# A change to a kernel

A Trainium2 kernel in Tile. Each change is traced through the code before it is run; then its result is given, and at the end why.

## The inputs

From the reference program:

~~~python
kernel_name = 'mk_adj_seq_d2_adj_256_1d97db'
~~~

The reference program's inputs, by name, type and shape:

~~~text
x: float32 [64, 256, 256]
adj: int32 [64, 256, 256]
L0_gnn_Wq: float32 [256, 256]
L0_gnn_bq: float32 [256]
L0_gnn_Wk: float32 [256, 256]
L0_gnn_bk: float32 [256]
L0_gnn_Wv: float32 [4, 256, 256]
L0_gnn_bv: float32 [4, 256]
L0_gnn_Wo: float32 [256, 256]
L0_gnn_bo: float32 [256]
L0_gnn_W1: float32 [256, 1024]
L0_gnn_b1: float32 [1024]
L0_gnn_W2: float32 [1024, 256]
L0_gnn_b2: float32 [256]
L0_gnn_g1: float32 [256]
L0_gnn_beta1: float32 [256]
L0_gnn_g2: float32 [256]
L0_gnn_beta2: float32 [256]
L1_gnn_W1: float32 [256, 256]
L1_gnn_a1: float32 [512, 1]
L1_gnn_W2: float32 [256, 256]
L1_gnn_a2: float32 [512, 1]
L1_gnn_w_ff1: float32 [256, 1024]
L1_gnn_b_ff1: float32 [1024]
L1_gnn_w_ff2: float32 [1024, 256]
L1_gnn_b_ff2: float32 [256]
L1_gnn_g_ln1: float32 [256]
L1_gnn_b_ln1: float32 [256]
L1_gnn_g_ln2: float32 [256]
L1_gnn_b_ln2: float32 [256]
~~~

## The kernel

This version passes the check below.

~~~python
import math
from contextlib import ExitStack
import concourse.bass as bass
import concourse.tile as tile
from concourse import mybir
from concourse.masks import make_identity
from concourse._compat import with_exitstack
F32 = mybir.dt.float32
I32 = mybir.dt.int32
U8 = mybir.dt.uint8
BF16 = mybir.dt.bfloat16
AF = mybir.ActivationFunctionType
ALU = mybir.AluOpType
AX = mybir.AxisListType
P = 128
EPS = 1e-5
ALPHA = 0.2
NEG = -9000000000000000.0
def _row(ap, n):
    return bass.AP(tensor=ap.tensor, offset=ap.offset, ap=[[0, P], [1, n]])
def _col(ap, n):
    return bass.AP(tensor=ap.tensor, offset=ap.offset, ap=[[1, P], [P, n // P]])
@with_exitstack
def kernel_body(
    ctx: ExitStack,
    tc: tile.TileContext,
    x, adj,
    Wq, bq, Wk, bk, Wv, bv, Wo, bo, W1, b1, W2, b2, g1, beta1, g2, beta2,
    gW1, ga1, gW2, ga2, w_ff1, b_ff1, w_ff2, b_ff2, g_ln1, b_ln1, g_ln2, b_ln2,
    out,
):
    nc = tc.nc
    B, N, D = x.shape
    R = Wv.shape[0]
    FF = W1.shape[1]
    H = 8
    DH = D // H
    KD = D // P
    KF = FF // P
    C = N // P
    HQ = P // DH
    EX = D + 4
    PERIOD = 60.0
    assert (N, D, R, FF, DH, C, HQ) == (256, 256, 4, 1024, 32, 2, 4)
    const = ctx.enter_context(tc.tile_pool(name="const", bufs=1))
    fp = ctx.enter_context(tc.tile_pool(name="front", bufs=2))
    ap = ctx.enter_context(tc.tile_pool(name="attn", bufs=2))
    bp = ctx.enter_context(tc.tile_pool(name="dense", bufs=2))
    small = ctx.enter_context(tc.tile_pool(name="small", bufs=6))
    ps_mm = ctx.enter_context(tc.tile_pool(name="ps_mm", bufs=3, space=bass.MemoryType.PSUM))
    ps_s = ctx.enter_context(tc.tile_pool(name="ps_s", bufs=1, space=bass.MemoryType.PSUM))
    ps_o = ctx.enter_context(tc.tile_pool(name="ps_o", bufs=1, space=bass.MemoryType.PSUM))
    def mm_tile(shape, name, dt=F32):
        return ps_mm.tile(shape, dt, tag="mm", name=name)
    def bc(t, shape):
        return t[:, None, :].to_broadcast(shape)
    ident = const.tile([P, P], F32, name="ident")
    make_identity(nc, ident)
    ident_h = const.tile([P, P], BF16, name="ident_h")
    nc.vector.tensor_copy(ident_h, ident)
    nhalf = const.tile([P, 2], F32, name="nhalf")
    nc.vector.memset(nhalf, -0.5)
    negc = const.tile([P, 1], F32, name="negc")
    nc.vector.memset(negc, NEG)
    def weight(w, name):
        k, n = w.shape[0] // P, w.shape[1]
        t = const.tile([P, k, n], F32, name=name)
        nc.scalar.dma_start(t, w.rearrange("(k p) n -> p k n", p=P))
        return t
    def rowvec(v, n, name):
        t = const.tile([P, n], F32, name=name)
        nc.scalar.dma_start(t, _row(v, n))
        return t
    def colvec(v, n, name):
        t = const.tile([P, n // P], F32, name=name)
        nc.scalar.dma_start(t, _col(v, n))
        return t
    def load_front(g):
        xin = fp.tile([P, C, D], F32, tag="xin", name=f"xin{g}")
        nc.sync.dma_start(xin, x[g].rearrange("(c p) d -> p c d", p=P))
        adi = fp.tile([P, C, N], I32, tag="adi", name=f"adi{g}")
        nc.sync.dma_start(adi, adj[g].rearrange("(c p) d -> p c d", p=P))
        return xin, adi
    loaded = {0: load_front(0)}
    wq, wk = weight(Wq, "wq"), weight(Wk, "wk")
    bq_c, bk_c = colvec(bq, D, "bq_c"), colvec(bk, D, "bk_c")
    scale = 1.0 / math.sqrt(DH)
    bqs_c = const.tile([P, KD], F32, name="bqs_c")
    nc.vector.tensor_scalar(bqs_c, bq_c, scale, None, op0=ALU.mult)
    wv = const.tile([P, KD, KD, R, P], F32, name="wv")
    for k in range(KD):
        for m in range(KD):
            nc.scalar.dma_start(
                wv[:, k, m], Wv[:, k * P:(k + 1) * P, m * P:(m + 1) * P].rearrange("r p n -> p r n"))
    bv_r = const.tile([P, KD, R, P], F32, name="bv_r")
    for m in range(KD):
        nc.scalar.dma_start(
            bv_r[:, m], bass.AP(tensor=bv.tensor, offset=bv.offset + m * P, ap=[[0, P], [D, R], [1, P]]))
    wo, bo_r = weight(Wo, "wo"), rowvec(bo, D, "bo_r")
    g1_r, be1_r = rowvec(g1, D, "g1_r"), rowvec(beta1, D, "be1_r")
    w1, b1_c = weight(W1, "w1"), colvec(b1, FF, "b1_c")
    w2, b2_r = weight(W2, "w2"), rowvec(b2, D, "b2_r")
    g2_r, be2_r = rowvec(g2, D, "g2_r"), rowvec(beta2, D, "be2_r")
    gw1 = bp.tile([P, KD, D], F32, tag="sT", name="gw1", bufs=3)
    nc.scalar.dma_start(gw1, gW1.rearrange("(k p) n -> p k n", p=P))
    gx = const.tile([P, KD, EX], F32, name="gx")
    nc.scalar.dma_start(gx[:, :, :D], gW2.rearrange("(k p) n -> p k n", p=P))
    a2c = const.tile([P, KD, 2], F32, name="a2c")
    for a, t, first in ((ga2, a2c, 0), (ga1, gx, D + 2)):
        for i, half in enumerate((1, 0)):
            nc.scalar.dma_start(
                t[:, :, first + i:first + i + 1],
                bass.AP(tensor=a.tensor, offset=a.offset + half * D, ap=[[1, P], [P, KD], [1, 1]]),
            )
    gext = const.tile([P, KD, EX], F32, name="gext")
    gl1_r, bl1_r = rowvec(g_ln1, D, "gl1_r"), rowvec(b_ln1, D, "bl1_r")
    f1, bf1_c = weight(w_ff1, "f1"), colvec(b_ff1, FF, "bf1_c")
    f2, bf2_r = weight(w_ff2, "f2"), rowvec(b_ff2, D, "bf2_r")
    gl2_r, bl2_r = rowvec(g_ln2, D, "gl2_r"), rowvec(b_ln2, D, "bl2_r")
    def gat_weights():
        def transposed(w, name):
            pt = mm_tile([P, KD, D], f"{name}_ps")
            for k in range(KD):
                for f in range(KD):
                    nc.tensor.transpose(pt[:, f, k * P:(k + 1) * P], w[:, k, f * P:(f + 1) * P], ident)
            t = bp.tile([P, KD, D], F32, tag="sT", name=name, bufs=3)
            nc.vector.tensor_copy(t, pt)
            return t
        w2T = transposed(gx, "gw2T")
        pu = mm_tile([P, KD, 2], "gu_ps")
        for k in range(KD):
            for f in range(KD):
                nc.tensor.matmul(pu[:, k, :], w2T[:, f, k * P:(k + 1) * P], a2c[:, f, :],
                                 start=(f == 0), stop=(f == KD - 1))
        nc.vector.tensor_copy(gx[:, :, D:D + 2], pu)
        w1T = transposed(gw1, "gw1T")
        for k in range(KD):
            p = mm_tile([P, EX], f"gext_ps{k}")
            for f in range(KD):
                nc.tensor.matmul(p, w1T[:, f, k * P:(k + 1) * P], gx[:, f, :],
                                 start=(f == 0), stop=(f == KD - 1))
            nc.vector.tensor_copy(gext[:, k, :], p)
    plan = []
    def at(t, f, *args):
        plan.append((t, len(plan), f, args))
    def by_feature(src, name, pool, tag, bufs):
        t = pool.tile([P, KD, N], F32, tag=tag, name=name, bufs=bufs)
        p = mm_tile([P, KD, N], f"{name}_ps")
        for k in range(KD):
            for c in range(C):
                nc.tensor.transpose(p[:, k, c * P:(c + 1) * P], src[:, c, k * P:(k + 1) * P], ident)
        nc.scalar.copy(t, p)
        return t
    class Norm:
        def __init__(self, gain, shift, name):
            self.gain, self.shift, self.name = gain, shift, name
        def stats(self, y):
            self.y, name = y, self.name
            st = small.tile([P, C, 6], F32, tag="st", name=f"st_{name}")
            self.mv = small.tile([P, C, 2], F32, tag="mv", name=f"mv_{name}")
            for c in range(C):
                nc.vector.bn_stats(st[:, c, :], y[:, c, :])
                nc.vector.bn_aggr(self.mv[:, c, :], st[:, c, :])
            self.ve = small.tile([P, C], F32, tag="ve", name=f"ve_{name}")
            nc.vector.tensor_scalar(self.ve, self.mv[:, :, 1], EPS, None, op0=ALU.add)
        def root(self):
            self.rs = small.tile([P, C], F32, tag="rs", name=f"rs_{self.name}")
            nc.gpsimd.tensor_tensor(self.rs, self.ve, nhalf, ALU.pow)
        def apply(self):
            for c in range(C):
                yc = self.y[:, c, :]
                nc.vector.scalar_tensor_tensor(yc, yc, self.mv[:, c, 0:1], self.gain,
                                               op0=ALU.subtract, op1=ALU.mult)
                nc.vector.scalar_tensor_tensor(yc, yc, self.rs[:, c:c + 1], self.shift,
                                               op0=ALU.mult, op1=ALU.add)
    class Ffn:
        def __init__(self, wa, ba, func, wb, row, name):
            self.wa, self.ba, self.func, self.wb, self.row, self.name = wa, ba, func, wb, row, name
        def begin(self, src):
            self.sT = by_feature(src, f"{self.name}_T", bp, "sT", 3)
            self.r = bp.tile([P, C, D], F32, tag="res", name=f"{self.name}_res", bufs=4)
            nc.gpsimd.tensor_tensor(self.r, src, bc(self.row, [P, C, D]), ALU.add)
        def up(self, f0):
            if f0 == 0:
                self.h = bp.tile([P, KF, N], F32, tag="ff", name=f"{self.name}_h")
            p = mm_tile([P, 2, N], f"{self.name}_ps{f0}")
            for f in range(f0, f0 + 2):
                for k in range(KD):
                    nc.tensor.matmul(p[:, f - f0, :], self.wa[:, k, f * P:(f + 1) * P], self.sT[:, k, :],
                                     start=(k == 0), stop=(k == KD - 1))
            for f in range(f0, f0 + 2):
                nc.scalar.activation(self.h[:, f, :], p[:, f - f0, :], self.func, bias=self.ba[:, f:f + 1])
        def down(self, c, f0):
            if (c, f0) == (0, 0):
                self.p = ps_o.tile([P, C, D], F32, tag="po", name=f"{self.name}_po")
            for f in range(f0, f0 + 2):
                nc.tensor.matmul(self.p[:, c, :], self.h[:, f, c * P:(c + 1) * P], self.wb[:, f, :],
                                 start=(f == 0), stop=(f == KF - 1))
        def end(self):
            nc.vector.tensor_tensor(self.r, self.p, self.r, ALU.add)
    class Graph:
        def __init__(self, g):
            self.g = g
        def load(self):
            if self.g not in loaded:
                loaded[self.g] = load_front(self.g)
        def x_by_feature(self):
            xin, adi = loaded.pop(self.g)
            self.adb = fp.tile([P, C, N], BF16, tag="adb", name=f"adb{self.g}")
            nc.gpsimd.tensor_copy(self.adb, adi)
            self.xT = by_feature(xin, f"xT{self.g}", fp, "xT", 2)
        def adj_transposed(self):
            p = mm_tile([P, C, N], f"aT_ps{self.g}", BF16)
            for jc in range(C):
                for ic in range(C):
                    nc.tensor.transpose(p[:, jc, ic * P:(ic + 1) * P],
                                        self.adb[:, ic, jc * P:(jc + 1) * P], ident_h)
            self.adT = fp.tile([P, C, N], BF16, tag="adT", name=f"adT{self.g}")
            nc.scalar.copy(self.adT, p)
        def mask(self, r):
            g = self.g
            if r == 0:
                self.rel = fp.tile([P, R - 1, C, N], U8, tag="rel", name=f"rel{g}", bufs=3)
                self.rel_l = fp.tile([P, C, N], BF16, tag="rell", name=f"rell{g}", bufs=3)
                self.no = fp.tile([P, C, N], U8, tag="no", name=f"no{g}", bufs=4)
            if r == R:
                nc.gpsimd.tensor_scalar(self.no, self.adT, 0.0, None, op0=ALU.is_le)
            else:
                nc.gpsimd.tensor_scalar(self.rel[:, r] if r < R - 1 else self.rel_l, self.adT, float(r), None,
                                        op0=ALU.is_equal)
        def queries_keys(self, m):
            g = self.g
            if m == 0:
                self.qT = fp.tile([P, KD, N], F32, tag="qT", name=f"qT{g}")
                self.kT = fp.tile([P, KD, N], F32, tag="kT", name=f"kT{g}")
            p = mm_tile([P, 2, N], f"qk_ps{g}_{m}")
            for i, w in enumerate((wq, wk)):
                for k in range(KD):
                    nc.tensor.matmul(p[:, i, :], w[:, k, m * P:(m + 1) * P], self.xT[:, k, :],
                                     start=(k == 0), stop=(k == KD - 1))
            for i, (t, s, bias) in enumerate(((self.qT, scale, bqs_c), (self.kT, 1.0, bk_c))):
                nc.scalar.activation(t[:, m, :], p[:, i, :], AF.Identity, bias=bias[:, m:m + 1], scale=s)
        def values(self, m, jc):
            if jc == 0:
                self.v = ap.tile([P, C, R, P], F32, tag="v", name=f"v{self.g}_{m}")
            p = mm_tile([P, R * P], f"v_ps{self.g}_{m}_{jc}")
            for k in range(KD):
                nc.tensor.matmul(p, self.xT[:, k, jc * P:(jc + 1) * P],
                                 wv[:, k, m].rearrange("p r n -> p (r n)"),
                                 start=(k == 0), stop=(k == KD - 1))
            nc.vector.tensor_tensor(self.v[:, jc].rearrange("p r n -> p (r n)"), p,
                                    bv_r[:, m].rearrange("p r n -> p (r n)"), ALU.add)
        def scores(self, m):
            self.s4 = ps_s.tile([P, HQ, C * N], F32, tag="s", name=f"s{self.g}_{m}")
            for ic in range(C):
                for h in range(HQ):
                    hp = slice(h * DH, (h + 1) * DH)
                    nc.tensor.matmul(self.s4[:, h, ic * N:(ic + 1) * N], self.qT[hp, m, ic * P:(ic + 1) * P],
                                     self.kT[hp, m, :], start=True, stop=True)
            self.nmax, self.e, self.den, self.rden, self.es, self.pm, self.pm_l = ([None] * HQ for _ in range(7))
        def maximum(self, m, h):
            self.nmax[h] = small.tile([P, C], F32, tag="nmax", name=f"nmax{self.g}_{m}_{h}")
            nc.vector.tensor_reduce(self.nmax[h], self.s4[:, h].rearrange("p (c n) -> p c n", c=C), AX.X,
                                    ALU.max, negate=True)
        def exponential(self, m, h):
            n = f"{self.g}_{m}_{h}"
            self.e[h] = e = ap.tile([P, C, N], F32, tag="e", name=f"e{n}", bufs=4)
            self.den[h] = small.tile([P, C], F32, tag="den", name=f"den{n}")
            for ic in range(C):
                nc.scalar.activation(e[:, ic, :], self.s4[:, h, ic * N:(ic + 1) * N], AF.Exp,
                                     bias=self.nmax[h][:, ic:ic + 1], accum_out=self.den[h][:, ic:ic + 1])
        def reciprocal(self, m, h):
            self.rden[h] = small.tile([P, C], F32, tag="rden", name=f"rden{self.g}_{m}_{h}")
            nc.vector.reciprocal(self.rden[h], self.den[h])
        def normalise(self, m, h):
            e = self.e[h]
            for ic in range(C):
                nc.gpsimd.tensor_scalar(e[:, ic, :], e[:, ic, :], self.rden[h][:, ic:ic + 1], 1.0,
                                        op0=ALU.mult, op1=ALU.mult)
        def transposed(self, m, h):
            for jc in range(C):
                for ic in range(C):
                    nc.tensor.transpose(self.s4[:, h, jc * N + ic * P:jc * N + (ic + 1) * P],
                                        self.e[h][:, ic, jc * P:(jc + 1) * P], ident)
        def masked(self, m, h):
            n = f"{self.g}_{m}_{h}"
            self.es[h] = ap.tile([P, C * N], F32, tag="es", name=f"es{n}")
            nc.scalar.copy(self.es[h], self.s4[:, h])
            self.pm[h] = ap.tile([P, R - 1, C * N], F32, tag="pm", name=f"pm{n}", bufs=4)
            nc.vector.tensor_tensor(self.pm[h], self.rel.rearrange("p r c n -> p r (c n)"),
                                    bc(self.s4[:, h], [P, R - 1, C * N]), ALU.mult)
        def masked_last(self, m, h):
            self.pm_l[h] = ap.tile([P, C * N], F32, tag="pm3", name=f"pm3{self.g}_{m}_{h}", bufs=4)
            nc.gpsimd.tensor_tensor(self.pm_l[h], self.rel_l.rearrange("p c n -> p (c n)"), self.es[h], ALU.mult)
        def heads_out(self, m, rs):
            if rs[0] == 0:
                self.po = mm_tile([P, N], f"po{self.g}_{m}")
            for r in rs:
                for jc in range(C):
                    js = slice(jc * N, (jc + 1) * N)
                    for h in range(HQ):
                        hp = slice(h * DH, (h + 1) * DH)
                        w = self.pm[h][:, r, js] if r < R - 1 else self.pm_l[h][:, js]
                        nc.tensor.matmul(self.po[hp, :], self.v[:, jc, r, hp], w,
                                         start=(r == 0 and jc == 0), stop=(r == R - 1 and jc == C - 1))
            if rs[-1] == R - 1:
                if m == 0:
                    self.oT = ap.tile([P, KD, N], F32, tag="oT", name=f"oT{self.g}")
                nc.scalar.copy(self.oT[:, m, :], self.po)
        def load_residual(self):
            self.y = bp.tile([P, C, D], F32, tag="y", name=f"y{self.g}")
            nc.sync.dma_start(self.y, x[self.g].rearrange("(c p) d -> p c d", p=P))
        def residual_bias(self):
            nc.gpsimd.tensor_tensor(self.y, self.y, bc(bo_r, [P, C, D]), ALU.add)
        def out_product(self):
            p = mm_tile([P, C, D], f"wo_ps{self.g}")
            for c in range(C):
                for m in range(KD):
                    nc.tensor.matmul(p[:, c, :], self.oT[:, m, c * P:(c + 1) * P], wo[:, m, :],
                                     start=(m == 0), stop=(m == KD - 1))
            nc.vector.tensor_tensor(self.y, p, self.y, ALU.add)
        def gat_first(self):
            self.hT = by_feature(self.ffa.r, f"hT{self.g}", bp, "sT", 3)
        def gat_product(self):
            self.w = bp.tile([P, C, EX], F32, tag="wh", name=f"ga{self.g}_wh", bufs=3)
            for c in range(C):
                p = mm_tile([P, EX], f"ga{self.g}_wps{c}")
                for k in range(KD):
                    nc.tensor.matmul(p, self.hT[:, k, c * P:(c + 1) * P], gext[:, k, :],
                                     start=(k == 0), stop=(k == KD - 1))
                nc.scalar.copy(self.w[:, c, :], p)
        def gat_scores(self, right, left, name):
            w = self.w
            pi = mm_tile([P, N], f"{name}_ips")
            for c in range(C):
                nc.tensor.transpose(pi[:, c * P:(c + 1) * P], w[:, c, left:left + 1].to_broadcast([P, P]), ident)
            self.z = bp.tile([P, C, N], F32, tag="z", name=f"{name}_z", bufs=3)
            for c in range(C):
                nc.scalar.activation(self.z[:, c, :], pi, AF.Identity, bias=w[:, c, right:right + 1])
        def gat_mask(self, name):
            z = self.z
            nc.vector.scalar_tensor_tensor(z, z, ALPHA, z, op0=ALU.mult, op1=ALU.max)
            nc.vector.copy_predicated(z, self.no, negc[:, :, None].to_broadcast([P, C, N]))
            self.gmax = small.tile([P, C], F32, tag="gmax", name=f"{name}_max")
            nc.vector.tensor_reduce(self.gmax, z, AX.X, ALU.max, negate=True)
        def gat_exponential(self, name):
            self.gden = small.tile([P, C], F32, tag="gden", name=f"{name}_den")
            for c in range(C):
                nc.scalar.activation(self.z[:, c, :], self.z[:, c, :], AF.Exp, bias=self.gmax[:, c:c + 1],
                                     accum_out=self.gden[:, c:c + 1])
        def gat_divide(self, left, name):
            rden = small.tile([P, C], F32, tag="grden", name=f"{name}_rden")
            nc.vector.reciprocal(rden, self.gden)
            for c in range(C):
                nc.vector.tensor_scalar(self.w[:, c, :left], self.w[:, c, :left], rden[:, c:c + 1], None,
                                        op0=ALU.mult)
        def gat_second(self):
            wb = bp.tile([P, C, EX], F32, tag="wh", name=f"gb{self.g}_wh", bufs=3)
            for ic in range(C):
                p = mm_tile([P, D + 2], f"h1_ps{self.g}_{ic}")
                for jc in range(C):
                    nc.tensor.matmul(p, self.z[:, jc, ic * P:(ic + 1) * P], self.w[:, jc, :D + 2],
                                     start=(jc == 0), stop=(jc == C - 1))
                nc.scalar.copy(wb[:, ic, :D + 2], p)
            self.w = wb
        def gat_out(self):
            p = mm_tile([P, C, D], f"h2_ps{self.g}")
            for ic in range(C):
                for jc in range(C):
                    nc.tensor.matmul(p[:, ic, :], self.z[:, jc, ic * P:(ic + 1) * P], self.w[:, jc, :D],
                                     start=(jc == 0), stop=(jc == C - 1))
            nc.vector.tensor_tensor(self.ffa.r, p, self.ffa.r, ALU.add)
        def store(self):
            nc.sync.dma_start(out[self.g].rearrange("(c p) d -> p c d", p=P), self.ffb.r)
        def timetable(self):
            g = self.g
            t0 = g * PERIOD
            def to(t, f, *args):
                at(t0 + t, f, *args)
            def norm(t, src, gain, shift, name):
                n = Norm(gain, shift, name)
                to(t, lambda: n.stats(src()))
                to(t + 1.5, n.root)
                to(t + 3.5, n.apply)
            def ffn(t_begin, t, f, src):
                to(t_begin, lambda: f.begin(src()))
                for i in range(KF // 2):
                    to(t + 3.75 * i, f.up, 2 * i)
                for i in range(KF):
                    to(t + 15.0 + 1.875 * i, f.down, i // 4, 2 * (i % 4))
                to(t + 30.0, f.end)
            to(-20.0, self.load)
            to(14.0, self.x_by_feature)
            to(17.0, self.adj_transposed)
            to(20.0, self.queries_keys, 0)
            to(24.0, self.queries_keys, 1)
            for r in range(R + 1):
                to(29.0 + 2.0 * r, self.mask, r)
            for m in range(KD):
                s = 38.0 + 30.0 * m
                to(s, self.scores, m)
                to(s + 2.0, self.values, m, 0)
                to(s + 14.0, self.values, m, 1)
                for h in range(HQ):
                    to(s + 1.5 + 0.9 * h, self.maximum, m, h)
                    to(s + 2.5 + 1.6 * h, self.exponential, m, h)
                    to(s + 4.2 + 1.6 * h, self.reciprocal, m, h)
                    to(s + 4.6 + 1.6 * h, self.normalise, m, h)
                    to(s + 8.0 + 3.0 * h, self.transposed, m, h)
                    to(s + 8.7 + 3.0 * h, self.masked, m, h)
                    to(s + 9.5 + 3.0 * h, self.masked_last, m, h)
                to(s + 22.0, self.heads_out, m, (0, 1))
                to(s + 24.0, self.heads_out, m, (2, 3))
            to(70.0, self.load_residual)
            to(85.0, self.residual_bias)
            to(95.0, self.out_product)
            norm(97.0, lambda: self.y, g1_r, be1_r, f"x1_{g}")
            self.ffa = Ffn(w1, b1_c, AF.Gelu, w2, b2_r, f"ffa{g}")
            ffn(106.0, 109.0, self.ffa, lambda: self.y)
            norm(139.2, lambda: self.ffa.r, g2_r, be2_r, f"x2_{g}")
            to(146.0, self.gat_first)
            to(147.5, self.gat_product)
            for t, left, name in ((150.0, D + 3, f"ga{g}"), (161.0, D + 1, f"gb{g}")):
                to(t, self.gat_scores, left - 1, left, name)
                to(t + 1.3, self.gat_mask, name)
                to(t + 4.0, self.gat_exponential, name)
                to(t + 6.0, self.gat_divide, left - 1 if left == D + 1 else left, name)
            to(158.5, self.gat_second)
            to(170.0, self.gat_out)
            norm(172.0, lambda: self.ffa.r, gl1_r, bl1_r, f"x3_{g}")
            self.ffb = Ffn(f1, bf1_c, AF.Relu, f2, bf2_r, f"ffb{g}")
            ffn(181.0, 199.0, self.ffb, lambda: self.ffa.r)
            norm(229.2, lambda: self.ffb.r, gl2_r, bl2_r, f"o{g}")
            to(234.0, self.store)
    at(2 * PERIOD, gat_weights)
    for g in range(B):
        Graph(g).timetable()
    with tc.manual_schedule():
        for _, _, f, args in sorted(plan, key=lambda p: p[:2]):
            f(*args)
_INS = ["x", "adj"] + ["L0_gnn_" + n for n in (
    "Wq", "bq", "Wk", "bk", "Wv", "bv", "Wo", "bo", "W1", "b1", "W2", "b2",
    "g1", "beta1", "g2", "beta2",
)] + ["L1_gnn_" + n for n in (
    "W1", "a1", "W2", "a2", "w_ff1", "b_ff1", "w_ff2", "b_ff2",
    "g_ln1", "b_ln1", "g_ln2", "b_ln2",
)]
_OUT = (64, 256, 256)
def kernel(**inputs):
    import numpy as _np
    import concourse.bacc as _bacc
    from concourse.bass_utils import run_bass_kernel_spmd as _run
    nc = _bacc.Bacc("TRN2", target_bir_lowering=False, num_devices=1)
    arrays, args = {}, []
    for name in _INS:
        a = _np.ascontiguousarray(inputs[name])
        arrays[f"in_{name}_dram"] = a
        args.append(nc.dram_tensor(f"in_{name}_dram", a.shape, mybir.dt.from_np(a.dtype), kind="ExternalInput").ap())
    args.append(nc.dram_tensor("out_0_dram", _OUT, F32, kind="ExternalOutput").ap())
    with tile.TileContext(nc) as tc:
        kernel_body(tc, *args)
    r = _run(nc, [arrays], core_ids=[0])
    return r.results[0]["out_0_dram"]
~~~

## The check

Each version is built for the chip and then run in the instruction-level simulator with its race detector on. The run must end, and the outputs must be finite and agree with the reference within bounds. A version can fail by a data race, a semaphore race, a deadlock, NaN or inf, wrong values, a read of memory that it has not written, or a refusal by the build. The simulator fills memory that was never written with NaN and refuses most reads of bytes that still belong to an earlier tile. Tile gives a tile its slot at its first write; tiles of one tag take their slots in the order in which the code first writes them, while other ready work may be reordered; a deadlock over slots is found when the kernel is built. The race detector takes semaphore waits and drains, with what follows from them, as order. Queue order serves between TensorE's matmuls and transposes, except in the row-tile case below; on another engine it does not order a compute instruction's write after an earlier compute instruction's read, whatever the distance. It also counts as data races, when nothing orders them, two engines on one PSUM bank and 32-partition quadrant, reads included; two matmuls from different row tiles of one tiling mode into one bank and quadrant; and two Pool instructions in which different Q7 cores both read or both write the same 16 partitions, the cores being counted from each operand's start partition. A wait on an engine's compute instruction covers its earlier compute instructions. Most reads of SBUF or PSUM bytes last written under another tensor's name are refused, padding included.

## Change 1, to the kernel above

~~~diff
--- before.py
+++ after.py
@@ -160,6 +160,7 @@
             self.mv = small.tile([P, C, 2], F32, tag="mv", name=f"mv_{name}")
             for c in range(C):
                 nc.vector.bn_stats(st[:, c, :], y[:, c, :])
+            for c in range(C):
                 nc.vector.bn_aggr(self.mv[:, c, :], st[:, c, :])
             self.ve = small.tile([P, C], F32, tag="ve", name=f"ve_{name}")
             nc.vector.tensor_scalar(self.ve, self.mv[:, :, 1], EPS, None, op0=ALU.add)
@@ -171,6 +172,8 @@
                 yc = self.y[:, c, :]
                 nc.vector.scalar_tensor_tensor(yc, yc, self.mv[:, c, 0:1], self.gain,
                                                op0=ALU.subtract, op1=ALU.mult)
+            for c in range(C):
+                yc = self.y[:, c, :]
                 nc.vector.scalar_tensor_tensor(yc, yc, self.rs[:, c:c + 1], self.shift,
                                                op0=ALU.mult, op1=ALU.add)
     class Ffn:
@@ -251,23 +254,23 @@
             nc.vector.tensor_tensor(self.v[:, jc].rearrange("p r n -> p (r n)"), p,
                                     bv_r[:, m].rearrange("p r n -> p (r n)"), ALU.add)
         def scores(self, m):
-            self.s4 = ps_s.tile([P, HQ, C * N], F32, tag="s", name=f"s{self.g}_{m}")
+            self.s4 = [ps_s.tile([P, C * N], F32, tag=f"s{h}", name=f"s{h}_{self.g}_{m}") for h in range(HQ)]
             for ic in range(C):
                 for h in range(HQ):
                     hp = slice(h * DH, (h + 1) * DH)
-                    nc.tensor.matmul(self.s4[:, h, ic * N:(ic + 1) * N], self.qT[hp, m, ic * P:(ic + 1) * P],
+                    nc.tensor.matmul(self.s4[h][:, ic * N:(ic + 1) * N], self.qT[hp, m, ic * P:(ic + 1) * P],
                                      self.kT[hp, m, :], start=True, stop=True)
             self.nmax, self.e, self.den, self.rden, self.es, self.pm, self.pm_l = ([None] * HQ for _ in range(7))
         def maximum(self, m, h):
             self.nmax[h] = small.tile([P, C], F32, tag="nmax", name=f"nmax{self.g}_{m}_{h}")
-            nc.vector.tensor_reduce(self.nmax[h], self.s4[:, h].rearrange("p (c n) -> p c n", c=C), AX.X,
+            nc.vector.tensor_reduce(self.nmax[h], self.s4[h].rearrange("p (c n) -> p c n", c=C), AX.X,
                                     ALU.max, negate=True)
         def exponential(self, m, h):
             n = f"{self.g}_{m}_{h}"
             self.e[h] = e = ap.tile([P, C, N], F32, tag="e", name=f"e{n}", bufs=4)
             self.den[h] = small.tile([P, C], F32, tag="den", name=f"den{n}")
             for ic in range(C):
-                nc.scalar.activation(e[:, ic, :], self.s4[:, h, ic * N:(ic + 1) * N], AF.Exp,
+                nc.scalar.activation(e[:, ic, :], self.s4[h][:, ic * N:(ic + 1) * N], AF.Exp,
                                      bias=self.nmax[h][:, ic:ic + 1], accum_out=self.den[h][:, ic:ic + 1])
         def reciprocal(self, m, h):
             self.rden[h] = small.tile([P, C], F32, tag="rden", name=f"rden{self.g}_{m}_{h}")
@@ -280,15 +283,15 @@
         def transposed(self, m, h):
             for jc in range(C):
                 for ic in range(C):
-                    nc.tensor.transpose(self.s4[:, h, jc * N + ic * P:jc * N + (ic + 1) * P],
+                    nc.tensor.transpose(self.s4[h][:, jc * N + ic * P:jc * N + (ic + 1) * P],
                                         self.e[h][:, ic, jc * P:(jc + 1) * P], ident)
         def masked(self, m, h):
             n = f"{self.g}_{m}_{h}"
             self.es[h] = ap.tile([P, C * N], F32, tag="es", name=f"es{n}")
-            nc.scalar.copy(self.es[h], self.s4[:, h])
+            nc.scalar.copy(self.es[h], self.s4[h])
             self.pm[h] = ap.tile([P, R - 1, C * N], F32, tag="pm", name=f"pm{n}", bufs=4)
             nc.vector.tensor_tensor(self.pm[h], self.rel.rearrange("p r c n -> p r (c n)"),
-                                    bc(self.s4[:, h], [P, R - 1, C * N]), ALU.mult)
+                                    bc(self.s4[h], [P, R - 1, C * N]), ALU.mult)
         def masked_last(self, m, h):
             self.pm_l[h] = ap.tile([P, C * N], F32, tag="pm3", name=f"pm3{self.g}_{m}_{h}", bufs=4)
             nc.gpsimd.tensor_tensor(self.pm_l[h], self.rel_l.rearrange("p c n -> p (c n)"), self.es[h], ALU.mult)
@@ -399,25 +402,25 @@
             for m in range(KD):
                 s = 38.0 + 30.0 * m
                 to(s, self.scores, m)
-                to(s + 2.0, self.values, m, 0)
-                to(s + 14.0, self.values, m, 1)
+                to(s - 6.0, self.values, m, 0)
+                to(s - 3.0, self.values, m, 1)
                 for h in range(HQ):
-                    to(s + 1.5 + 0.9 * h, self.maximum, m, h)
-                    to(s + 2.5 + 1.6 * h, self.exponential, m, h)
-                    to(s + 4.2 + 1.6 * h, self.reciprocal, m, h)
-                    to(s + 4.6 + 1.6 * h, self.normalise, m, h)
-                    to(s + 8.0 + 3.0 * h, self.transposed, m, h)
-                    to(s + 8.7 + 3.0 * h, self.masked, m, h)
-                    to(s + 9.5 + 3.0 * h, self.masked_last, m, h)
-                to(s + 22.0, self.heads_out, m, (0, 1))
-                to(s + 24.0, self.heads_out, m, (2, 3))
+                    to(s + 1.5 + 0.75 * h, self.maximum, m, h)
+                    to(s + 2.5 + 1.4 * h, self.exponential, m, h)
+                    to(s + 5.5 + 1.5 * h, self.reciprocal, m, h)
+                    to(s + 6.0 + 1.5 * h, self.normalise, m, h)
+                    to(s + 11.0 + 3.0 * h, self.transposed, m, h)
+                    to(s + 11.7 + 3.0 * h, self.masked, m, h)
+                    to(s + 12.5 + 3.0 * h, self.masked_last, m, h)
+                to(s + 25.0, self.heads_out, m, (0, 1))
+                to(s + 27.0, self.heads_out, m, (2, 3))
             to(70.0, self.load_residual)
             to(85.0, self.residual_bias)
-            to(95.0, self.out_product)
-            norm(97.0, lambda: self.y, g1_r, be1_r, f"x1_{g}")
+            to(97.0, self.out_product)
+            norm(99.0, lambda: self.y, g1_r, be1_r, f"x1_{g}")
             self.ffa = Ffn(w1, b1_c, AF.Gelu, w2, b2_r, f"ffa{g}")
-            ffn(106.0, 109.0, self.ffa, lambda: self.y)
-            norm(139.2, lambda: self.ffa.r, g2_r, be2_r, f"x2_{g}")
+            ffn(107.0, 110.0, self.ffa, lambda: self.y)
+            norm(140.2, lambda: self.ffa.r, g2_r, be2_r, f"x2_{g}")
             to(146.0, self.gat_first)
             to(147.5, self.gat_product)
             for t, left, name in ((150.0, D + 3, f"ga{g}"), (161.0, D + 1, f"gb{g}")):
@@ -429,9 +432,9 @@
             to(170.0, self.gat_out)
             norm(172.0, lambda: self.ffa.r, gl1_r, bl1_r, f"x3_{g}")
             self.ffb = Ffn(f1, bf1_c, AF.Relu, f2, bf2_r, f"ffb{g}")
-            ffn(181.0, 199.0, self.ffb, lambda: self.ffa.r)
-            norm(229.2, lambda: self.ffb.r, gl2_r, bl2_r, f"o{g}")
-            to(234.0, self.store)
+            ffn(181.0, 200.0, self.ffb, lambda: self.ffa.r)
+            norm(230.2, lambda: self.ffb.r, gl2_r, bl2_r, f"o{g}")
+            to(235.0, self.store)
     at(2 * PERIOD, gat_weights)
     for g in range(B):
         Graph(g).timetable()
~~~

### Trace

1. The diff, hunk by hunk.
- `Norm.stats`: the loop over `c` is split, so both `bn_stats` come before both `bn_aggr`. It touches `st` and `mv`.
- `Norm.apply`: the loop is split, so both first passes come before both second passes. It touches `y`, `mv` and `rs`.
- `scores`: one four-bank `s4` tile under tag `s` becomes a list of four `[P, 512]` F32 tiles under tags `s0`..`s3`.
- `maximum`, `exponential`, `transposed`, `masked`: `self.s4[:, h]` becomes `self.s4[h]`.
- `timetable`: `values` moves from `s + 2`/`s + 14` to `s - 6`/`s - 3`. The softmax stages move by a few units, and `heads_out` moves to `s + 25`/`s + 27`.
- `timetable`, later part: `out_product`, the norms, the two `Ffn` blocks and `store` move by 1 to 2 units.

2. `stats`. `bn_stats(st[:, c, :], ...)` for c = 0, 1 writes disjoint six-element runs, then `bn_aggr` reads `st[:, 0]` and `st[:, 1]`. Both were written under the same name, and Tile adds the waits. This closes at `nc.vector.bn_aggr(self.mv[:, c, :], st[:, c, :])`.

3. `apply`. Is `yc` stale in the second loop? The second loop binds `yc = self.y[:, c, :]` again before use, so each half gets its first pass and then its second. The values are unchanged.

4. PSUM space. `ps_mm` has 3 buffers of one bank. Its largest tile is `[P, 2, 256]` or `[P, 512]` F32, which is 2048 bytes. `ps_s` now has four tags with one buffer each, 512 x 4 = 2048 bytes, so 4 banks. `ps_o` has one. 3 + 4 + 1 = 8 banks of 8, so it fits.

5. Row tiles in `scores`. Head h contracts over partitions 32h to 32h+31, so four row tiles are in use. Do two of them write one bank? Head h writes only `self.s4[h]`, a bank of its own, for both `ic`. The transposes into that bank contract over all 128 partitions and depend on `e[h]`, which depends on reads of the scores. No two row tiles share a bank.

6. Operands of the list form. `self.s4[h].rearrange("p (c n) -> p c n", c=C)` is `[P, 2, 256]` and matches `nmax` `[P, 2]`. `bc(self.s4[h], [P, R - 1, C * N])` inserts an axis with `t[:, None, :]` into a two-dimensional tile. Only one VectorE input is in PSUM, because `rel` is in SBUF. All are legal.

7. Slots of `s0`..`s3`. For graph 0, m = 0, `scores` stands at 38 and the last reader is `masked(0, 3)` at 38 + 11.7 + 9 = 58.7. m = 1 writes at 68, its last reader is at 88.7, and graph 1 starts at 98. Every new first write comes after the readers of the slot's previous tile, so no cycle arises.

8. Softmax order for h = 3, m = 0: maximum 41.75, exponential 44.7, reciprocal 48, normalise 48.5, transposed 58, masked 58.7, masked_last 59.5. For h = 0: 39.5, 40.5, 43.5, 44, 49, 49.7, 50.5. Each producer precedes its consumer. Four `den` and four `nmax` are live against 6 buffers, and `e` has four buffers for four heads.

9. `values` moved. The tile is held in one attribute: `if jc == 0: self.v = ap.tile([P, C, R, P], ...)`. It is not indexed by `m`. For m = 0, s = 38, `values(0, 0)` stands at 32 and `values(0, 1)` at 35. `xT` was made at 14 and is read in time. For m = 1, s = 68, `values(1, 0)` stands at 62 and `values(1, 1)` at 65.

10. When is `self.v` of m = 0 read? `heads_out` for m = 0 now stands at 38 + 25 = 63 and 38 + 27 = 65. Its operand is `self.v[:, jc, r, hp]`, looked up when the function is called. Is the m = 0 tile still bound at 63? At 62, `values(1, 0)` has already replaced `self.v` with the tile `v0_1`. The calls run in `sorted(plan, key=lambda p: p[:2])` order, so 62 comes before 63. The binding is Python state, so no reordering of ready instructions can restore it.

11. The contents of `v0_1` at 63. `values(1, 0)` wrote only `self.v[:, 0]`, through `nc.vector.tensor_tensor(self.v[:, jc]...` with jc = 0. `heads_out(0, (0, 1))` runs r = 0, jc = 0 and h = 0..3 on that half, which holds the value columns of m = 1. It then runs jc = 1 and names `self.v[:, 1, 0, hp]`, which no instruction has yet written.

12. Could `values(1, 1)` come before it? It stands at 65, after 63. At 65 it ties with `heads_out(0, (2, 3))`, and the tie is broken by `len(plan)`. The m = 0 body is appended before the m = 1 body, so this second `heads_out` also runs first and also reads half 1 unwritten. All 16 matmuls with jc = 1, four heads for each of four r, take unwritten weights.

13. Do older bytes stand there? Tag `v` has two buffers. For graph 0, `v0_0` takes one at its first write and `v0_1` the other, and neither was used earlier under this tag. Half 1 of `v0_1` is therefore never-written memory, and the later write at 65 becomes a write after that read. For later graphs the slot would hold bytes of an earlier `v` tile, also a refused read.

14. In the version before the change, `values(1, 0)` stood at 70 and `heads_out` for m = 0 at 60 and 62, so the attribute still named `v0_0`. The move by itself creates the overlap.

15. Remaining places. `po0_0` holds one `mm` slot from 63 to 65 while no other `mm` tile is made between, so no slot cycle appears. `out_product` at 97 follows `heads_out(1, (2, 3))` at 95. `y` is normalised at 99 to 102.5 and read at 107. `ffa` ends at 140 before its norm at 140.2, `ffb` ends at 230 before 230.2, and `store` at 235 follows `apply` at 233.7. `po` of `ps_o` is used 125 to 140 and 215 to 230, which modulo 60 is 5 to 20 and 35 to 50, without overlap.

16. Weighing. The build finds room and no cycle in what was traced. The certain fault is the early rebinding of `self.v`. Wrong values would follow from half 0, and NaN from half 1 if the read were let through, but the read of the unwritten `self.v[:, 1]` in graph 0, m = 0 comes before either can reach an output. The forecast is a failure by a read of memory never written.

Verdict before the run: it reads memory that it has not written, or goes out of bounds (chance of passing: 2 in 100).

### Result

The version read memory that it had not written, or went out of bounds.

~~~text
RuntimeError: Attempt to read data for sbuf tensor v0_1_305 (id: 80) accessed memory that's uninitialized
~~~

## Trying a fix

Steps 10 to 13 found it: `v0_1` in the message is the tile that `values(1, 0)` bound at 62, and its half 1 is unwritten when `heads_out(0, (0, 1))` reads it at 63. The likely allocation suffixes 305 and 80 need no repair. Each `m` needs its own reference.

~~~diff
--- before.py
+++ after.py
@@ -205,4 +205,5 @@
         def __init__(self, g):
             self.g = g
+            self.v = [None] * KD
         def load(self):
             if self.g not in loaded:
@@ -246,5 +247,5 @@
         def values(self, m, jc):
             if jc == 0:
-                self.v = ap.tile([P, C, R, P], F32, tag="v", name=f"v{self.g}_{m}")
+                self.v[m] = ap.tile([P, C, R, P], F32, tag="v", name=f"v{self.g}_{m}")
             p = mm_tile([P, R * P], f"v_ps{self.g}_{m}_{jc}")
             for k in range(KD):
@@ -252,5 +253,5 @@
                                  wv[:, k, m].rearrange("p r n -> p (r n)"),
                                  start=(k == 0), stop=(k == KD - 1))
-            nc.vector.tensor_tensor(self.v[:, jc].rearrange("p r n -> p (r n)"), p,
+            nc.vector.tensor_tensor(self.v[m][:, jc].rearrange("p r n -> p (r n)"), p,
                                     bv_r[:, m].rearrange("p r n -> p (r n)"), ALU.add)
         def scores(self, m):
@@ -305,5 +306,5 @@
                         hp = slice(h * DH, (h + 1) * DH)
                         w = self.pm[h][:, r, js] if r < R - 1 else self.pm_l[h][:, js]
-                        nc.tensor.matmul(self.po[hp, :], self.v[:, jc, r, hp], w,
+                        nc.tensor.matmul(self.po[hp, :], self.v[m][:, jc, r, hp], w,
                                          start=(r == 0 and jc == 0), stop=(r == R - 1 and jc == C - 1))
             if rs[-1] == R - 1:
~~~

`heads_out` for m = 0 now reads `v0_0`, whose halves are written at 32 and 35. Two `v` buffers suffice: `v0_0` is last read at 65, before `v1_0` at 92, and `v0_1` at 95, before `v1_1` at 122. The tables `pm` and `pm_l` are rebound only at 68. No space is added; the main risk left is a fault that the early stop hid, which the retraced slots make small. Chance of passing: 92 in 100.

The patched version passed the check.

The run confirms that the patched version passes; it was not run on a chip. The patch cures the fault: each `m` keeps its own `v` tile, so `heads_out` names the right one. Nothing is given up: no buffer is added, and every time of the change stays. One correction: "allocation suffixes 305 and 80" is false for 80, which the message prints as "id: 80"; calling 305 a suffix of an allocation is a guess.

## Why change 1 failed

The rule comes from the code: the calls run in sorted time order, and `heads_out` looks up its operand when it is called, so an attribute not indexed by `m` names whichever tile was bound last. In the first kernel the same lines were protected by time: the heads at 60 and 62, `values(1, 0)` at 70. A chip would be harmed too (not run): the matmuls name the wrong tile.

The trace in hindsight. The forecast was right. Step 10 decided it, and steps 11 to 13 carry it to the unwritten half.

Step 1 is false twice. "the norms, the two `Ffn` blocks and `store` move by 1 to 2 units": the `x3` norm stays at 172.0 and the `ffb` begin at 181.0. "The softmax stages move by a few units": `maximum` moves by 0 to 0.45 and `exponential` by 0 to 0.6. Neither touches the finding. Step 14's "The move by itself creates the overlap" holds only for the two moves together: with `heads_out` left at 60 and 62, `values(1, 0)` at 62 would lose its tie with `heads_out(0, (2, 3))` and come after the last read.

The first run got as far as the simulator, so the four PSUM tags fit and the build found no deadlock over slots. The pass of the patched version adds that no race of row tiles was hidden behind the first fault.

To carry over. When a change moves a producer earlier or a reader later in a timetable, check every attribute that passes between them: if the attribute is not indexed by the loop variable, compare the time of the next assignment with the last read of the previous iteration's tile. At equal times, the call that was put into the plan first runs first.
